# A change to a kernel

A Trainium2 kernel in raw Bass. Each change is traced through the code before it is run; then its result is given, and at the end why.

## The inputs

From the reference program:

~~~python
kernel_name = 'mk_seq_preln_d1_jaxref_r4_6f2c23'
~~~

The reference program's inputs, by name, type and shape:

~~~text
L0_attn_x: float32 [2, 2048, 256]
L0_attn_Wq: float32 [256, 256]
L0_attn_bq: float32 [256]
L0_attn_Wk: float32 [256, 256]
L0_attn_bk: float32 [256]
L0_attn_Wv: float32 [256, 256]
L0_attn_bv: float32 [256]
L0_attn_Wo: float32 [256, 256]
L0_attn_bo: float32 [256]
L0_ffn_gate_w: float32 [8, 256]
L0_ffn_up_w: float32 [8, 256, 256]
L0_ffn_up_b: float32 [8, 256]
L0_ffn_down_w: float32 [8, 256, 256]
L0_ffn_down_b: float32 [8, 256]
L0_ffn_sh_up_w: float32 [256, 256]
L0_ffn_sh_up_b: float32 [256]
L0_ffn_sh_down_w: float32 [256, 256]
L0_ffn_sh_down_b: float32 [256]
~~~

## The kernel

This version passes the check below. Parts that the changes do not touch are left out, as marked.

~~~python
from contextlib import ExitStack
import concourse.bass as bass
from concourse import mybir
P = 128
ALU = mybir.AluOpType
ACT = mybir.ActivationFunctionType
AX_X = mybir.AxisListType.X
F32 = mybir.dt.float32
F32R = mybir.dt.float32r
B, T, D = 2, 2048, 256
H, DH = 16, 16
NE = 8
HID = 256
TOK = 512
CH = TOK // P
NT = B * T // TOK
TPB = T // TOK
KC = D // P
HG = 4
NG = H // HG
HH = H // KC
SLOT = 32
# ... lines 23 to 67 stand in the diff
    with ExitStack() as ctx:
        def sb(name, shape, dtype=F32):
            return ctx.enter_context(nc.sbuf_tensor(name, shape, dtype))
        def sem(name):
            return ctx.enter_context(nc.semaphore(name))
# ... lines 73 to 76 left out
        down_hi = sb("down_hi", [P, NE + 1, KC, D], F32R)
        down_lo = sb("down_lo", [P, NE + 1, KC, D], F32R)
# ... lines 79 to 86 left out
        rank = sb("rank_sb", [P, CH, NE])
        select_f = sb("select_f", [P, NE])
        bqk = sb("bqk", [P, 2 * KC])
        bqk_minus = sb("bqk_minus", [P, 2 * KC])
# ... lines 91 to 97 stand in the diff
        q_map = xn_q[:, :].rearrange("p (k n) -> p k n", k=KC)
        xT_hi = sb("xT_hi", [P, KC, TOK], F32R)
        xT_lo = sb("xT_lo", [P, KC, TOK], F32R)
        q_diag = sb("q_diag", [P, 2, H, P])
        k_map = sb("k_map", [P, KC, TOK])
        k_tok = sb("k_tok", [P, CH, D])
        v_slot = sb("v_slot", [P, CH, H, SLOT])
        work = sb("work", [P, 2, TOK])
        state = sb("state", [P, 2, KC, HH * SLOT])
        carry = sb("carry", [P, 2, H, VW])
        o_slot = sb("o_slot", [P, TOK])
        den = sb("den", [P, H])
        rden = sb("rden", [P, H])
        o_tok = sb("o_tok", [P, D])
        oT_hi = sb("oT_hi", [P, KC, P], F32R)
        oT_lo = sb("oT_lo", [P, KC, P], F32R)
# ... lines 114 to 123 stand in the diff
        r_b = sb("r_b", [P, CH, NE])
        r_first = sb("r_first", [P, CH, NE])
        r_rest = sb("r_rest", [P, CH, NE])
        r_s = sb("r_s", [P, 8, CH])
        comb = sb("comb", [P, CH, SLOT])
        combT = sb("combT", [P, TOK], F32R)
        h = sb("h", [P, KC, TOK])
        h_hi = sb("h_hi", [P, KC, TOK], F32R)
        h_lo = sb("h_lo", [P, KC, TOK], F32R)
        ab = [ctx.enter_context(nc.psum_tensor(f"ab{i}", [P, TOK], F32)) for i in range(2)]
        ob = ctx.enter_context(nc.psum_tensor("ob", [P, TOK], F32))
        cb = ctx.enter_context(nc.psum_tensor("cb", [P, TOK], F32))
        zb = [ctx.enter_context(nc.psum_tensor(f"zb{i}", [P, TOK], F32)) for i in range(KC)]
        yb = [ctx.enter_context(nc.psum_tensor(f"yb{i}", [P, TOK], F32)) for i in range(KC)]
# ... lines 138 to 145 left out
        x_loaded = sem("x_loaded")
        ln1_stats, ln1_mean, ln1_var = sem("ln1_stats"), sem("ln1_mean"), sem("ln1_var")
        ln1_rstd, xn_ready, x_biased = sem("ln1_rstd"), sem("xn_ready"), sem("x_biased")
        ab_full = [sem(f"ab_full{i}") for i in range(2)]
        ab_free = [sem(f"ab_free{i}") for i in range(2)]
        ob_free = sem("ob_free")
        ob_logits, ob_logitsT = sem("ob_logits"), sem("ob_logitsT")
# ... lines 153 to 155 left out
        q_spread = [sem(f"q_spread{i}") for i in range(2)]
        state_ready = sem("state_ready")
        group_done = sem("group_done")
        den_ready, rden_ready = sem("den_ready"), sem("rden_ready")
        ln2_stats, ln2_mean, ln2_var = sem("ln2_stats"), sem("ln2_mean"), sem("ln2_var")
        ln2_rstd, x2n_ready = sem("ln2_rstd"), sem("x2n_ready")
        router = sem("router")
        router_exp = sem("router_exp")
        combT_ready = sem("combT_ready")
        z_full = sem("z_full")
# ... lines 166 to 200 stand in the diff
        NUM_ATT = len(mats)
        for e in range(NE + 1):
            mats.append((up_hi[:, e], up_lo[:, e], w_up[e]))
            mats.append((down_hi[:, e], down_lo[:, e], w_down[e]))
        def staged(n):
# ... lines 206 to 212 stand in the diff
        @block.sync
        def _(sp):
            x_rows = x.rearrange("(t c p) d -> t p c d", c=CH, p=P)
            out_rows = out.rearrange("(t c p) d -> t p c d", c=CH, p=P)
            consts = [(bqk[:, :], b_qk), (bvo[:, :, :], b_vo), (ident[:, :], ident_in), (causal[:, :], causal_in),
                      (select_f[:, :], select_in), (rank[:, :, :], rank_in), (bup[:, :], b_up)]
            def load_mat(n):
                if n >= NUM_STAGE:
                    sp.wait_ge(mat_lo, n - NUM_STAGE + 1)
# ... lines 222 to 244 stand in the diff
                load_mat(n)
            for dst, src in consts:
                sp.dma_start(dst, src).then_inc(const_loaded, 16)
            sp.wait_ge(zeroed, 1)
# ... lines 249 to 277 stand in the diff
        def _(pool):
            pool.memset(q_diag[:, :, :, :], 0.0)
            pool.memset(minus_half[:, :], -0.5)
# ... lines 281 to 283 left out
            pool.memset(state[:, :, :, :], 0.0)
            pool.memset(f32(combT[:, :]), 0.0).then_inc(zeroed, 1)
            pool.wait_ge(zeroed, 1)
# ... lines 287 to 315 stand in the diff
                pe.matmul(dst, w_hi, x_hi, start=first, stop=False)
                pe.matmul(dst, w_hi, x_lo, start=False, stop=False)
                return pe.matmul(dst, w_lo, x_hi, start=False, stop=last)
            def project(name, k, t):
                m = ATT_MATS.index(name.lower())
                bank_is_free(pe, (name, k), t)
                for kc in range(KC):
                    last = split_product(bank((name, k))[:, :], att_hi[m][:, kc, P * k:P * (k + 1)],
                                         att_lo[m][:, kc, P * k:P * (k + 1)], xT_hi[:, kc, :], xT_lo[:, kc, :],
                                         kc == 0, kc == KC - 1)
                last.then_inc(full_sem((name, k)), 1)
            def core(c, half, t):
# ... lines 328 to 336 stand in the diff
                    bank_is_free(pe, ("A", NG * c + g), t)
                    pe.matmul(bank(("A", NG * c + g))[:, :], k_map[:, k, P * c:P * (c + 1)],
                              q_diag[:, c % 2, HG * g:HG * (g + 1), :], start=True, stop=True)\
                        .then_inc(full_sem(("A", NG * c + g)), 1)
                if half == 0:
                    wait(pe, ob_free, OB_PER_TILE * t + c)
# ... lines 343 to 361 stand in the diff
                    core(c // 2, c % 2, t)
                    return
                if name in ("Q", "K"):
# ... lines 365 to 427 left out
                if name == "OT":
# ... lines 429 to 431 left out
                    for k in range(KC):
                        last = pe.transpose(dst[:, P * k:P * (k + 1)], o_tok[:, P * k:P * (k + 1)], ident[:, :])
                if name == "OP":
# ... lines 435 to 437 left out
                    for kc in range(KC):
                        last = split_product(dst[:, 0:D], oT_hi[:, kc, :], oT_lo[:, kc, :],
                                             att_hi[3][:, kc, :], att_lo[3][:, kc, :], kc == 0, kc == KC - 1)
                if name == "X2T":
                    wait(pe, x2n_ready, CH * t + c + 1)
                    bank_is_free(pe, product, t)
# ... lines 444 to 456 stand in the diff
                        last = split_product(zb[m][:, :], up_hi[:, e, kc, P * m:P * (m + 1)],
                                             up_lo[:, e, kc, P * m:P * (m + 1)], x2T_hi[:, t % 2, kc, :],
                                             x2T_lo[:, t % 2, kc, :], kc == 0, kc == KC - 1)
# ... lines 460 to 466 stand in the diff
            def share_broadcast(e, t):
                if e > 0:
                    wait(pe, h_scaled, KC * (NE * t + e))
                pe.matmul(cb[:, :], select[:, e:e + 1].to_broadcast([P, P]), combT[:, :],
                          start=True, stop=True).then_inc(cb_full, 1)
# ... lines 472 to 476 left out
            def down(e, t):
                for k in range(KC):
                    wait(pe, h_lo_ready, KC * (NE + 1) * t + KC * e + k + 1)
# ... lines 480 to 504 stand in the diff
                    if e <= NE and g % 2 == 0:
                        up(e, t_exp)
                        if e == 0:
                            share_transpose(t_exp)
                    if e <= NE and g % 2 == 1:
                        if e == 0:
                            wait(pe, combT_ready, t_exp + 1)
                        if e < NE:
                            share_broadcast(e, t_exp)
                        if e == 0:
# ... lines 515 to 533 stand in the diff
                act.wait_ge(stage_loaded[n % NUM_STAGE], 16 * (n // NUM_STAGE + 1))
                act.activation(mats[n][0], staged(n), ACT.Copy).then_inc(mat_hi, 1)
            def attention_product(name, c, t):
# ... lines 537 to 577 left out
                if name == "LG":
                    wait(act, ob_logits, t + 1)
                    bank_is_full(act, ("T", CH - 1), t)
                    act.activation(o_slot[0:NE, :], ob[0:NE, :], ACT.Copy).then_inc(ob_free, 1)
# ... lines 582 to 597 stand in the diff
                for m in range(KC):
                    if e < NE:
# ... lines 600 to 611 stand in the diff
                        continue
                    e = g // 2
                    if e <= NE and g % 2 == 0:
                        hidden(e, t_exp)
                        if e == 0:
                            wait(act, cb_full, CB_PER_TILE * t_exp + 1)
                            act.activation(combT[0:SLOT, :], cb[0:SLOT, :], ACT.Copy).then_inc(combT_ready, 1)
# ... lines 619 to 627 stand in the diff
                if n == 0:
                    act.wait_ge(const_loaded, 16 * 8)
# ... lines 630 to 641 stand in the diff
                return ap.unsqueeze(2).to_broadcast([P, CH, n])
            def norm_input(t):
# ... lines 644 to 664 stand in the diff
                product = (name, c)
                if name == "LN1":
                    wait(dve, xT_hi_ready, KC * t + c + 1)
                    dve.tensor_tensor(xT_lo[:, c, :], bank(product)[:, :], f32(xT_hi[:, c, :]),
                                      ALU.subtract).then_inc(free_sem(product), 1)
                if name in ("Q", "K"):
# ... lines 671 to 673 left out
                    dst = q_map if name == "Q" else k_map
                    dve.tensor_tensor(dst[:, c, :], work[:, 0, :], work[:, 1, :], ALU.add).then_inc(mapped, 1)
                if name == "V":
                    bank_is_full(dve, product, t)
                    if c == 0:
                        wait(dve, group_done, NG * CH * t)
                    dve.tensor_tensor(v_slot[:, 2 * c:2 * c + 2, :, 0:DH],
                                      bank(product)[:, :].rearrange("p (j h d) -> p j h d", j=2, h=H),
                                      bvo[:, 0:1, :].rearrange("p j (h d) -> p j h d", h=H).to_broadcast(
# ... lines 683 to 692 stand in the diff
                        wait(dve, group_done, NG * (CH * t + c))
                    bank_is_full(dve, product, t)
                    dst = slots((c + 1) % 2) if c < CH - 1 else carry[:, 1, :, :]
                    dve.tensor_tensor(dst, bank(product)[:, 0:H * VW].rearrange("p (h w) -> p h w", h=H),
                                      slots(c % 2), ALU.add).then_inc(free_sem(product), 1)
# ... lines 698 to 706 left out
                                          ALU.mult).then_inc(free_sem(("A", n)), 1)
# ... lines 708 to 718 left out
                if name == "OT":
                    wait(dve, oT_hi_ready, CH * t + c + 1)
                    dve.tensor_tensor(oT_lo[:, :, :], bank(product)[:, 0:D].rearrange("p (k n) -> p k n", k=KC),
                                      f32(oT_hi[:, :, :]), ALU.subtract).then_inc(free_sem(product), 1)
                if name == "OP":
                    n = CH * t + c + 1
                    bank_is_full(dve, product, t)
# ... lines 726 to 732 stand in the diff
                    dve.bn_stats(stats[:, c, :], x2[:, t % 2, c, :]).then_inc(ln2_stats, 1)
                    wait(dve, ln2_stats, n)
                    part_from_wait(dve)
                    dve.bn_aggr(mv[:, c, :], stats[:, c, :]).then_inc(ln2_mean, 1)
                    wait(dve, ln2_mean, n)
                    dve.tensor_scalar(var[:, c:c + 1], mv[:, c, 1:2], EPS_LN, None, ALU.add).then_inc(ln2_var, 1)
                if name == "X2T":
                    wait(dve, x2T_hi_ready, CH * t + c + 1)
                    dve.tensor_tensor(x2T_lo[:, t % 2, :, P * c:P * (c + 1)],
                                      bank(product)[:, 0:D].rearrange("p (k n) -> p k n", k=KC),
# ... lines 743 to 751 stand in the diff
                if c > 0:
# ... lines 753 to 803 stand in the diff
                        n = KC * ((NE + 1) * t + e) + m
                        wait(dve, h_ready, n + 1)
                        if m == 0:
                            wait(dve, cb_full, CB_PER_TILE * t + 2 + e)
                        ins = dve.tensor_tensor(h[:, m, :], cb[:, :], h[:, m, :], ALU.mult)
                        ins.then_inc(h_scaled, 1)
# ... lines 810 to 828 stand in the diff
                    add_residual(t_exp)
            dve.wait_ge(zeroed, 1)
            dve.memset(v_slot[:, :, :, DH:VW], 1.0)
            dve.memset(comb[:, :, 2 * NE:2 * NE + 1], 1.0).then_inc(slots_set, 1)
            dve.wait_ge(const_loaded, 16 * 8)
# ... lines 834 to 843 stand in the diff
    from concourse.bass_utils import run_bass_kernel_spmd as run
    a = {k: np.ascontiguousarray(v) for k, v in inputs.items()}
# ... lines 846 to 880 left out
~~~

## The check

Each version is built for the chip and then run in the instruction-level simulator with its race detector on. The run must end, and the outputs must be finite and agree with the reference within bounds. A version can fail by a data race, a semaphore race, a deadlock, NaN or inf, wrong values, a read of memory that it has not written, or a refusal by the build. The simulator fills memory that was never written with NaN and refuses most reads of bytes that still belong to an earlier tile.

## Change 1, to the kernel above

~~~diff
--- before.py
+++ after.py
@@ -23,45 +23,50 @@
 VW = DH + 1
 EPS_LN = 1e-5
 EPS_DEN = 1e-6
-GAPS = 20
-GAP_OF = {("LN1", k): 0 for k in range(KC)}
-GAP_OF.update({("Q", k): 1 for k in range(KC)})
-GAP_OF.update({("K", k): 1 for k in range(KC)})
-GAP_OF.update({("V", k): 2 for k in range(CH // 2)})
-GAP_OF.update({("KT", k): 3 for k in range(CH // 2)})
-CORE = 5
-def gap_products():
-    gaps = [[] for _ in range(GAPS)]
-    for (name, k), g in GAP_OF.items():
-        gaps[g].append((name, k))
-    for c in range(CH):
-        gaps[CORE + 2 * c].append(("U", c))
-    for g in range(CORE, GAPS):
-        for c in range(CH):
-            for name, after in (("X2T", 6), ("OP", 4), ("OT", 3), ("T", 2)):
-                if g == CORE + 2 * c + after:
-                    gaps[g].append((name, c))
-        for c in range(CH):
-            if g - CORE - 2 * c in (0, 1):
-                half = g - CORE - 2 * c
-                gaps[g].append(("CORE", 2 * c + half))
-    gaps[GAPS - 2].append(("LG", 0))
-    gaps[GAPS - 1].append(("LGT", 0))
-    return gaps
-GAP = gap_products()
-ORDER = []
-for _products in GAP:
-    for _name, _k in _products:
-        if _name == "CORE":
-            ORDER += [("A", 2 * _k), ("A", 2 * _k + 1)]
-        elif _name not in ("LG", "LGT"):
-            ORDER.append((_name, _k))
-INDEX = {product: n for n, product in enumerate(ORDER)}
-PER_BANK = len(ORDER) // 2
-assert len(ORDER) % 2 == 0
+GAP = [
+    [("CORE", 0), ("U", 0)],
+    [("CORE", 1)],
+    [("CORE", 2), ("T", 0), ("U", 1)],
+    [("CORE", 3), ("OT", 0)],
+    [("CORE", 4), ("OP", 0), ("T", 1), ("U", 2)],
+    [("CORE", 5), ("OT", 1)],
+    [("CORE", 6), ("X2T", 0), ("OP", 1), ("T", 2), ("U", 3)],
+    [("CORE", 7), ("OT", 2)],
+    [("X2T", 1), ("OP", 2), ("T", 3)],
+    [("OT", 3)],
+    [("X2T", 2), ("OP", 3), ("LN1", 0), ("LN1", 1)],
+    [("Q", 0)],
+    [("X2T", 3), ("Q", 1)],
+    [("LG", 0), ("K", 0)],
+    [("LGT", 0), ("K", 1)],
+    [("V", 0)],
+    [("V", 1)],
+    [("KT", 0)],
+    [("KT", 1)],
+    [],
+]
+GAPS = len(GAP)
+FRONT_ORDER = [p for products in GAP for p in products if p[0] in ("LN1", "Q", "K", "V", "KT")]
+BEFORE_LN1 = 9
+ROUTE_AT = 15
+def assign_banks():
+    bank_of, place, count, last = {}, {}, [0, 0], 1
+    for products in GAP:
+        for name, k in products:
+            if name in ("LG", "LGT"):
+                continue
+            for product in ([("A", 2 * k), ("A", 2 * k + 1)] if name == "CORE" else [(name, k)]):
+                last = k % 2 if product in FRONT_ORDER else 1 - last
+                bank_of[product] = last
+                place[product] = count[last]
+                count[last] += 1
+    return bank_of, place, count
+BANK, PLACE, PER_STEP = assign_banks()
+FIRST = {p: [q for q in FRONT_ORDER if BANK[q] == BANK[p]].index(p) for p in FRONT_ORDER}
+FIRST_COUNT = [len([q for q in FRONT_ORDER if BANK[q] == b]) for b in range(2)]
 ATT_MATS = ("q", "k", "v", "o")
 NUM_STAGE = 2
-CB_PER_TILE = 1 + NE + 2
+CB_PER_TILE = 1 + NE
 OB_PER_TILE = CH + 1
 ROUTER_STEPS = 23
 def build(nc, x, w_att, w_up, w_down, w_gate, b_qk, b_vo, b_up, b_down, ident_in, causal_in, select_in, rank_in, out):
@@ -91,7 +96,7 @@
         bvo = sb("bvo", [P, 2, D])
         bup = sb("bup", [P, (NE + 1) * KC])
         minus_half = sb("minus_half", [P, CH])
-        x_in = sb("x_in", [P, CH, D])
+        x_in = sb("x_in", [P, 2, CH, D])
         x2 = sb("x2", [P, 2, CH, D])
         xn_q = sb("xn_q", [P, CH * D])
         xn = xn_q[:, :].rearrange("p (c d) -> p c d", c=CH)
@@ -114,10 +119,10 @@
         x2n = sb("x2n", [P, D])
         x2T_hi = sb("x2T_hi", [P, 2, KC, TOK], F32R)
         x2T_lo = sb("x2T_lo", [P, 2, KC, TOK], F32R)
-        stats = sb("stats", [P, CH, 6])
-        mv = sb("mv", [P, CH, 2])
-        var = sb("var", [P, CH])
-        rstd = sb("rstd", [P, CH])
+        stats1, stats = sb("stats1", [P, CH, 6]), sb("stats", [P, CH, 6])
+        mv1, mv = sb("mv1", [P, CH, 2]), sb("mv", [P, CH, 2])
+        var1, var = sb("var1", [P, CH]), sb("var", [P, CH])
+        rstd1, rstd = sb("rstd1", [P, CH]), sb("rstd", [P, CH])
         r_e = sb("r_e", [P, CH, NE])
         r_p = sb("r_p", [P, CH, NE])
         r_a = sb("r_a", [P, CH, NE])
@@ -166,35 +171,43 @@
         h_ready = sem("h_ready")
         cb_full = sem("cb_full")
         h_scaled, h_hi_ready, h_lo_ready = sem("h_scaled"), sem("h_hi_ready"), sem("h_lo_ready")
-        down_done = sem("down_done")
+        down_done, y_summed = sem("down_done"), sem("y_summed")
+        out_full = sem("out_full")
         y_ready = sem("y_ready")
         out_ready = sem("out_ready")
         out_stored = sem("out_stored")
         def f32(ap):
             return ap.bitcast(F32)
-        primed = {id(s): n for s, n in ((y_ready, 1), (out_ready, 1), (cb_full, 1), (down_done, 1), (out_stored, 16))}
+        primed = {id(s): n for s, n in ((y_ready, 1), (out_ready, 1), (out_full, 1), (down_done, 1), (y_summed, 1),
+                                         (cb_full, 1), (out_stored, 16))}
         def wait(eng, s, value):
             if not (isinstance(value, int) and value <= 0):
                 eng.wait_ge(s, value + primed.get(id(s), 0))
         def part_from_wait(eng):
             eng.nop(nofuse=True)
         def bank(product):
-            return ab[INDEX[product] % 2]
+            return ab[BANK[product]]
+        def before(product, t):
+            b = BANK[product]
+            if product not in FRONT_ORDER:
+                return FIRST_COUNT[b] + PER_STEP[b] * t + PLACE[product]
+            if isinstance(t, int) and t <= 0:
+                return FIRST[product] if t == 0 else -1
+            return FIRST_COUNT[b] + PER_STEP[b] * (t - 1) + PLACE[product]
         def bank_is_free(eng, product, t):
-            n = INDEX[product]
-            wait(eng, ab_free[n % 2], PER_BANK * t + n // 2)
+            wait(eng, ab_free[BANK[product]], before(product, t))
         def bank_is_full(eng, product, t):
-            n = INDEX[product]
-            wait(eng, ab_full[n % 2], PER_BANK * t + n // 2 + 1)
+            if not (isinstance(t, int) and t < 0):
+                wait(eng, ab_full[BANK[product]], before(product, t) + 1)
         def consumed(eng, product, t):
-            n = INDEX[product]
-            wait(eng, ab_free[n % 2], PER_BANK * t + n // 2 + 1)
+            if not (isinstance(t, int) and t < 0):
+                wait(eng, ab_free[BANK[product]], before(product, t) + 1)
         def other_bank(product, earlier):
-            return INDEX[product] % 2 != INDEX[earlier] % 2
+            return BANK[product] != BANK[earlier]
         def full_sem(product):
-            return ab_full[INDEX[product] % 2]
+            return ab_full[BANK[product]]
         def free_sem(product):
-            return ab_free[INDEX[product] % 2]
+            return ab_free[BANK[product]]
         mats = [(att_hi[i][:, :, :], att_lo[i][:, :, :], w_att[i]) for i in range(3)]
         mats.append((gate_hi[:, :, :], gate_lo[:, :, :], w_gate))
         mats.append((att_hi[3][:, :, :], att_lo[3][:, :, :], w_att[3]))
@@ -206,7 +219,7 @@
             width = mats[n][2].shape[2]
             return stage[n % NUM_STAGE][:, 0:KC * width].rearrange("p (k n) -> p k n", k=KC)
         def mats_of_gap(g):
-            per = (len(mats) - NUM_ATT + GAPS - 3) // (GAPS - 2)
+            per = -(-(len(mats) - NUM_ATT) // (GAPS - 2))
             first = NUM_ATT + per * g
             return range(min(first, len(mats)), min(first + per, len(mats)))
         block = ctx.enter_context(nc.Block())
@@ -222,23 +235,36 @@
                     sp.wait_ge(mat_hi, n - NUM_STAGE + 1)
                 sp.dma_start(staged(n), mats[n][2]).then_inc(stage_loaded[n % NUM_STAGE], 16)
             def load_x(t):
-                sp.dma_start(x_in[:, :, :], x_rows[t]).then_inc(x_loaded, 16)
+                sp.dma_start(x_in[:, t % 2, :, :], x_rows[t]).then_inc(x_loaded, 16)
             def spread_q(t, c):
                 if c == 0:
                     wait(sp, mapped, 2 * KC * t + KC)
                     wait(sp, zeroed, 1)
                 wait(sp, group_done, NG * CH * t + NG * (c - 1))
-                for head in range(H):
-                    k, r = head // HH, DH * (head % HH)
-                    sp.dma_start(q_diag[r:r + DH, c % 2, head, :],
-                                 q_map[r:r + DH, k, P * c:P * (c + 1)]).then_inc(q_spread[c % 2], 16)
-            def attention(t):
-                for c in range(CH):
-                    spread_q(t, c)
+                for i in range(HH):
+                    sp.dma_start(q_diag[DH * i:DH * (i + 1), c % 2, :, :].rearrange(
+                        "p (k i) n -> p i k n", k=KC)[:, i, :, :],
+                        q_map[DH * i:DH * (i + 1), :, P * c:P * (c + 1)]).then_inc(q_spread[c % 2], 16)
+            def step(t_core, t_front, t_exp):
+                spread_q(t_core, 2)
+                spread_q(t_core, 3)
+                if t_front is not None:
+                    if not (isinstance(t_front, int) and t_front + 1 >= NT):
+                        consumed(sp, ("OP", CH - 1), t_core)
+                        load_x(t_front + 1)
+                    spread_q(t_front, 0)
+                    spread_q(t_front, 1)
+                if t_exp is not None:
+                    store(t_exp)
+            def store(t):
+                wait(sp, out_ready, 2 * (t + 1))
+                sp.dma_start(out_rows[t], x2[:, t % 2, :, :]).then_inc(out_stored, 16)
             sp.sem_inc(y_ready, 1)
             sp.sem_inc(out_ready, 1)
             sp.sem_inc(cb_full, 1)
             sp.sem_inc(down_done, 1)
+            sp.sem_inc(y_summed, 1)
+            sp.sem_inc(out_full, 1)
             sp.sem_inc(out_stored, 16)
             load_x(0)
             for n in range(2):
@@ -249,29 +275,26 @@
             sp.dma_start(h[:, 0, 0:D], b_down).then_inc(const_loaded, 16)
             for n in range(2, NUM_ATT):
                 load_mat(n)
+            load_x(1)
+            spread_q(0, 0)
+            spread_q(0, 1)
             for g in range(GAPS):
                 for n in mats_of_gap(g):
                     load_mat(n)
-                if g == 1:
-                    spread_q(0, 0)
-                    spread_q(0, 1)
-                if g == CORE + 1:
+                if g == 2:
                     spread_q(0, 2)
-                if g == CORE + 3:
+                if g == 4:
                     spread_q(0, 3)
-            def store(t):
-                wait(sp, out_ready, 2 * (t + 1))
-                sp.dma_start(out_rows[t], x2[:, t % 2, :, :]).then_inc(out_stored, 16)
-            def next_x(t):
-                consumed(sp, ("OP", CH - 1), t - 1)
-                load_x(t)
-            next_x(1)
-            with sp.Fori(1, NT - 1) as t:
-                attention(t)
-                next_x(t + 1)
-                store(t - 1)
-            attention(NT - 1)
-            store(NT - 2)
+                if g == 11:
+                    consumed(sp, ("OP", CH - 1), 0)
+                    load_x(2)
+                if g == 12:
+                    spread_q(1, 0)
+                    spread_q(1, 1)
+            with sp.Fori(1, NT - 2) as t:
+                step(t, t + 1, t - 1)
+            step(NT - 2, NT - 1, NT - 3)
+            step(NT - 1, None, NT - 2)
             store(NT - 1)
             wait(sp, out_stored, 16 * NT)
         @block.gpsimd
@@ -287,29 +310,37 @@
             def split_lo(n):
                 pool.wait_ge(mat_hi, n + 1)
                 pool.tensor_tensor(mats[n][1], staged(n), f32(mats[n][0]), ALU.subtract).then_inc(mat_lo, 1)
-            def attention_gap(g, t):
-                if g == 0:
-                    wait(pool, ln1_var, t + 1)
-                    pool.tensor_tensor(rstd[:, :], var[:, :], minus_half[:, :], ALU.pow).then_inc(ln1_rstd, 1)
-                    wait(pool, xn_ready, t + 1)
-                    pool.tensor_tensor(x_in[:, :, :], x_in[:, :, :],
-                                       bvo[:, 1:2, :].to_broadcast([P, CH, D]), ALU.add).then_inc(x_biased, 1)
-                for name, c in GAP[g]:
-                    if name == "OP":
-                        wait(pool, ln2_var, CH * t + c + 1)
-                        pool.tensor_tensor(rstd[:, c:c + 1], var[:, c:c + 1], minus_half[:, c:c + 1],
-                                           ALU.pow).then_inc(ln2_rstd, 1)
+            def input_rstd(t):
+                wait(pool, ln1_var, t + 1)
+                pool.tensor_tensor(rstd1[:, :], var1[:, :], minus_half[:, :], ALU.pow).then_inc(ln1_rstd, 1)
+            def bias_input(t):
+                wait(pool, xn_ready, t + 1)
+                pool.tensor_tensor(x_in[:, t % 2, :, :], x_in[:, t % 2, :, :],
+                                   bvo[:, 1:2, :].to_broadcast([P, CH, D]), ALU.add).then_inc(x_biased, 1)
+            def step(t_core, t_front, t_exp):
+                for g in range(GAPS):
+                    if g == BEFORE_LN1 and t_front is not None:
+                        input_rstd(t_front)
+                    if g == BEFORE_LN1 + 3 and t_front is not None:
+                        bias_input(t_front)
+                    for name, c in GAP[g]:
+                        if name == "OP" and t_core is not None:
+                            wait(pool, ln2_var, CH * t_core + c + 1)
+                            pool.tensor_tensor(rstd[:, c:c + 1], var[:, c:c + 1], minus_half[:, c:c + 1],
+                                               ALU.pow).then_inc(ln2_rstd, 1)
+                    if t_exp is None:
+                        for n in mats_of_gap(g):
+                            split_lo(n)
             for n in range(NUM_ATT):
                 split_lo(n)
                 if n == 0:
                     pool.wait_ge(const_loaded, 16 * 8)
-            for g in range(GAPS):
-                attention_gap(g, 0)
-                for n in mats_of_gap(g):
-                    split_lo(n)
-            with pool.Fori(1, NT) as t:
-                for g in range(GAPS):
-                    attention_gap(g, t)
+                    input_rstd(0)
+            bias_input(0)
+            step(0, 1, None)
+            with pool.Fori(1, NT - 1) as t:
+                step(t, t + 1, t - 1)
+            step(NT - 1, None, NT - 2)
         @block.tensor
         def _(pe):
             def split_product(dst, w_hi, w_lo, x_hi, x_lo, first, last):
@@ -328,9 +359,9 @@
                 groups = (2 * half, 2 * half + 1)
                 if half == 0:
                     if c % 2 == 0:
-                        wait(pe, q_spread[0], 16 * H * (2 * t + c // 2 + 1))
+                        wait(pe, q_spread[0], 16 * HH * (2 * t + c // 2 + 1))
                     else:
-                        wait(pe, q_spread[1], 16 * H * (2 * t + c // 2 + 1))
+                        wait(pe, q_spread[1], 16 * HH * (2 * t + c // 2 + 1))
                     wait(pe, mapped, 2 * KC * (t + 1))
                 for g in groups:
                     k = g * HG // HH
@@ -343,19 +374,21 @@
                     if c == 0:
                         wait(pe, router, ROUTER_STEPS * t)
                         wait(pe, state_ready, t + 1)
-                    elif other_bank(("A", NG * c), ("U", c - 1)):
+                    else:
                         consumed(pe, ("U", c - 1), t)
                 for g in groups:
                     k = g * HG // HH
+                    for i in range(HG):
+                        head = HG * g + i
+                        at = SLOT * (head % HH)
+                        pe.matmul(ob[SLOT * i:SLOT * (i + 1), P * g:P * (g + 1)], state[:, c % 2, k, at:at + SLOT],
+                                  q_diag[:, c % 2, head, :], start=g == 0, stop=False, skip_group_check=True)
+                for g in groups:
                     consumed(pe, ("A", NG * c + g), t)
                     for i in range(HG):
-                        head = HG * g + i
-                        dst = ob[SLOT * i:SLOT * (i + 1), P * g:P * (g + 1)]
-                        at = SLOT * (head % HH)
-                        pe.matmul(dst, state[:, c % 2, k, at:at + SLOT], q_diag[:, c % 2, head, :],
-                                  start=True, stop=False)
-                        last = pe.matmul(dst, v_slot[:, c, head, :], work[:, g % 2, P * i:P * (i + 1)],
-                                         start=False, stop=True)
+                        last = pe.matmul(ob[SLOT * i:SLOT * (i + 1), P * g:P * (g + 1)],
+                                         v_slot[:, c, HG * g + i, :], work[:, g % 2, P * i:P * (i + 1)],
+                                         start=False, stop=True, skip_group_check=True)
                     last.then_inc(group_done, 1)
             def attention_product(name, c, t):
                 if name == "CORE":
@@ -444,13 +477,15 @@
                     for k in range(KC):
                         last = pe.transpose(dst[:, P * k:P * (k + 1)], x2n[:, P * k:P * (k + 1)], ident[:, :])
                 last.then_inc(full_sem(product), 1)
-            def attention_gap(g, t):
+            def attention_gap(g, t_core, t_front):
                 for name, c in GAP[g]:
-                    attention_product(name, c, t)
+                    t = t_front if (name, c) in FRONT_ORDER else t_core
+                    if t is not None:
+                        attention_product(name, c, t)
             def up(e, t):
                 for m in range(KC):
                     if e == 0:
-                        wait(pe, y_ready, KC * t)
+                        wait(pe, out_ready, 2 * t)
                     else:
                         wait(pe, h_ready, KC * ((NE + 1) * t + e - 1) + m + 1)
                     for kc in range(KC):
@@ -460,7 +495,7 @@
                     last.then_inc(z_full, 1)
             def share_transpose(t):
                 wait(pe, router, ROUTER_STEPS * (t + 1))
-                wait(pe, out_ready, 2 * t)
+                wait(pe, down_done, NE * t)
                 for j in range(CH):
                     last = pe.transpose(cb[0:SLOT, P * j:P * (j + 1)], comb[:, j, :], ident[:, :])
                 last.then_inc(cb_full, 1)
@@ -480,25 +515,30 @@
                     for m in range(KC):
                         last = split_product(yb[m][:, :], down_hi[:, e, k, P * m:P * (m + 1)],
                                              down_lo[:, e, k, P * m:P * (m + 1)], h_hi[:, k, :], h_lo[:, k, :],
-                                             False, e == NE and k == KC - 1)
+                                             False, False)
                 last.then_inc(down_done, 1)
+            def down_last(t):
+                wait(pe, h_lo_ready, KC * (NE + 1) * (t + 1))
+                for m in range(KC):
+                    for k in range(KC):
+                        last = split_product(yb[m][:, :], down_hi[:, NE, k, P * m:P * (m + 1)],
+                                             down_lo[:, NE, k, P * m:P * (m + 1)], h_hi[:, k, :], h_lo[:, k, :],
+                                             False, k == KC - 1)
+                    last.then_inc(y_summed, 1)
             def out_transpose(t):
                 for j in range(2):
-                    wait(pe, y_ready, KC * (t + 1))
                     if j == 0:
-                        wait(pe, h_scaled, KC * NE * (t + 1))
-                    else:
-                        wait(pe, out_ready, 2 * t + 1)
+                        wait(pe, h_ready, KC * (NE + 1) * (t + 1))
                     for i in range(2):
                         for k in range(KC):
+                            wait(pe, y_ready, KC * t + k + 1)
                             at = P * (2 * j + i)
-                            last = pe.transpose(cb[:, D * i + P * k:D * i + P * (k + 1)], h[:, k, at:at + P],
+                            last = pe.transpose(zb[j][:, D * i + P * k:D * i + P * (k + 1)], h[:, k, at:at + P],
                                                 ident[:, :])
-                    last.then_inc(cb_full, 1)
-            def step(t_att, t_exp):
+                    last.then_inc(out_full, 1)
+            def step(t_core, t_front, t_exp):
                 for g in range(GAPS):
-                    if t_att is not None:
-                        attention_gap(g, t_att)
+                    attention_gap(g, t_core, t_front)
                     if t_exp is None:
                         continue
                     e = g // 2
@@ -515,19 +555,21 @@
                             down_bias(t_exp)
                         if e > 0:
                             down(e - 1, t_exp)
-                    if g == GAPS - 2:
-                        down(NE, t_exp)
-                if t_exp is not None:
-                    out_transpose(t_exp)
+                    if g == GAPS - 1:
+                        down_last(t_exp)
+                        out_transpose(t_exp)
             pe.wait_ge(const_loaded, 16 * 8)
             pe.wait_ge(slots_set, 1)
-            step(0, None)
+            for name, c in FRONT_ORDER:
+                attention_product(name, c, 0)
+            step(0, 1, None)
             pe.wait_ge(mat_lo, len(mats))
             pe.wait_ge(small_lo, 1)
             pe.wait_ge(small_hi, 2)
-            with pe.Fori(1, NT) as t:
-                step(t, t - 1)
-            step(None, NT - 1)
+            with pe.Fori(1, NT - 1) as t:
+                step(t, t + 1, t - 1)
+            step(NT - 1, None, NT - 2)
+            step(None, None, NT - 1)
         @block.scalar
         def _(act):
             def split_hi(n):
@@ -582,16 +624,18 @@
                 if name == "LGT":
                     wait(act, router, ROUTER_STEPS * t + 2)
                     act.activation(r_e[:, :, :], r_a[:, :, :], ACT.Exp).then_inc(router_exp, 1)
-            def attention_gap(g, t):
+            def attention_gap(g, t_core, t_front):
                 for name, c in GAP[g]:
-                    attention_product(name, c, t)
+                    t = t_front if (name, c) in FRONT_ORDER else t_core
+                    if t is not None:
+                        attention_product(name, c, t)
             def hidden(e, t):
                 for m in range(KC):
                     wait(act, z_full, KC * ((NE + 1) * t + e) + m + 1)
                     if e > 0:
                         wait(act, h_lo_ready, KC * ((NE + 1) * t + e - 1) + m + 1)
                     else:
-                        wait(act, cb_full, CB_PER_TILE * t)
+                        wait(act, out_full, 2 * t)
                     act.activation(h[:, m, :], zb[m][:, :], ACT.Silu,
                                    bias=bup[:, KC * e + m:KC * e + m + 1]).then_inc(h_ready, 1)
             def hidden_hi(e, t):
@@ -600,12 +644,14 @@
                         wait(act, h_scaled, KC * (NE * t + e) + m + 1)
                     else:
                         wait(act, h_ready, KC * ((NE + 1) * t + e) + m + 1)
-                    wait(act, down_done, (NE + 1) * t + e)
+                    if e == 0:
+                        wait(act, y_summed, KC * t)
+                    else:
+                        wait(act, down_done, NE * t + e)
                     act.activation(h_hi[:, m, :], h[:, m, :], ACT.Copy).then_inc(h_hi_ready, 1)
-            def step(t_att, t_exp):
+            def step(t_core, t_front, t_exp):
                 for g in range(GAPS):
-                    if t_att is not None:
-                        attention_gap(g, t_att)
+                    attention_gap(g, t_core, t_front)
                     if t_exp is None:
                         for n in mats_of_gap(g):
                             split_hi(n)
@@ -619,9 +665,9 @@
                     if e <= NE and g % 2 == 1:
                         hidden_hi(e, t_exp)
                 if t_exp is not None:
-                    wait(act, down_done, (NE + 1) * (t_exp + 1))
                     wait(act, h_lo_ready, KC * (NE + 1) * (t_exp + 1))
                     for m in range(KC):
+                        wait(act, y_summed, KC * t_exp + m + 1)
                         act.activation(h[:, m, :], yb[m][:, :], ACT.Copy).then_inc(y_ready, 1)
             for n in range(NUM_ATT):
                 split_hi(n)
@@ -630,12 +676,15 @@
                     act.activation(select[:, :], select_f[:, :], ACT.Copy).then_inc(small_hi, 1)
                     act.activation(bdown_hi[:, :], h[:, 0, 0:D], ACT.Copy).then_inc(small_hi, 1)
             act.wait_ge(slots_set, 2)
-            step(0, None)
+            for name, c in FRONT_ORDER:
+                attention_product(name, c, 0)
+            step(0, 1, None)
             act.wait_ge(small_lo, 1)
             act.wait_ge(zeroed, 1)
-            with act.Fori(1, NT) as t:
-                step(t, t - 1)
-            step(None, NT - 1)
+            with act.Fori(1, NT - 1) as t:
+                step(t, t + 1, t - 1)
+            step(NT - 1, None, NT - 2)
+            step(None, None, NT - 1)
         @block.vector
         def _(dve):
             def per_token(ap, n):
@@ -644,21 +693,20 @@
                 wait(dve, x_loaded, 16 * (t + 1))
                 wait(dve, ln1_rstd, t)
                 for c in range(CH):
-                    last = dve.bn_stats(stats[:, c, :], x_in[:, c, :])
+                    last = dve.bn_stats(stats1[:, c, :], x_in[:, t % 2, c, :])
                 last.then_inc(ln1_stats, 1)
                 wait(dve, ln1_stats, t + 1)
                 part_from_wait(dve)
                 for c in range(CH):
-                    last = dve.bn_aggr(mv[:, c, :], stats[:, c, :])
+                    last = dve.bn_aggr(mv1[:, c, :], stats1[:, c, :])
                 last.then_inc(ln1_mean, 1)
                 wait(dve, ln1_mean, t + 1)
-                wait(dve, ln2_rstd, CH * t)
-                dve.tensor_scalar(var[:, :], mv[:, :, 1], EPS_LN, None, ALU.add).then_inc(ln1_var, 1)
+                dve.tensor_scalar(var1[:, :], mv1[:, :, 1], EPS_LN, None, ALU.add).then_inc(ln1_var, 1)
                 wait(dve, ln1_rstd, t + 1)
-                wait(dve, q_spread[0], 32 * H * t)
-                wait(dve, q_spread[1], 32 * H * t)
+                wait(dve, q_spread[0], 32 * HH * t)
+                wait(dve, q_spread[1], 32 * HH * t)
                 for c in range(CH):
-                    last = dve.tensor_scalar(xn[:, c, :], x_in[:, c, :], mv[:, c, 0:1], rstd[:, c:c + 1],
+                    last = dve.tensor_scalar(xn[:, c, :], x_in[:, t % 2, c, :], mv1[:, c, 0:1], rstd1[:, c:c + 1],
                                              ALU.subtract, ALU.mult)
                 last.then_inc(xn_ready, 1)
             def attention_product(name, c, t):
@@ -683,10 +731,6 @@
                                           [P, 2, H, DH]), ALU.add).then_inc(free_sem(product), 1)
                 if name == "U":
                     if c == 0:
-                        consumed(dve, ("U", CH - 1), t - 1)
-                        wait(dve, group_done, NG * CH * t)
-                        dve.tensor_copy(slots(0), carry[:, (t % TPB + TPB - 1) // TPB, :, :])\
-                            .then_inc(state_ready, 1)
                         wait(dve, state_ready, t + 1)
                     else:
                         consumed(dve, ("U", c - 1), t)
@@ -726,7 +770,7 @@
                     if c == 0:
                         wait(dve, x_biased, t + 1)
                         wait(dve, out_stored, 16 * (t - 1))
-                    dve.tensor_tensor(x2[:, t % 2, c, :], bank(product)[:, 0:D], x_in[:, c, :],
+                    dve.tensor_tensor(x2[:, t % 2, c, :], bank(product)[:, 0:D], x_in[:, t % 2, c, :],
                                       ALU.add).then_inc(free_sem(product), 1)
                     consumed(dve, product, t)
                     part_from_wait(dve)
@@ -743,9 +787,14 @@
                                       f32(x2T_hi[:, t % 2, :, P * c:P * (c + 1)]),
                                       ALU.subtract).then_inc(free_sem(product), 1)
                 if name == "LGT":
-                    route(t)
+                    wait(dve, ob_logitsT, t + 1)
+                    route(0, t)
             def slots(i):
                 return state[:, i, :, :].rearrange("p k (h s) -> p (k h) s", s=SLOT)[:, :, 0:VW]
+            def take_state(t):
+                consumed(dve, ("U", CH - 1), t - 1)
+                wait(dve, group_done, NG * CH * t)
+                dve.tensor_copy(slots(0), carry[:, (t % TPB + TPB - 1) // TPB, :, :]).then_inc(state_ready, 1)
             def norm_residual(c, t):
                 n = CH * t + c + 1
                 wait(dve, ln2_rstd, n)
@@ -753,51 +802,61 @@
                     bank_is_full(dve, ("X2T", c - 1), t)
                 dve.tensor_scalar(x2n[:, :], x2[:, t % 2, c, :], mv[:, c, 0:1], rstd[:, c:c + 1],
                                   ALU.subtract, ALU.mult).then_inc(x2n_ready, 1)
-            def route(t):
-                done = [0]
+            def route(part, t):
+                done = [0, 2, 8, 16][part:part + 1]
                 def then(ins):
                     done[0] += 1
                     ins.then_inc(router, 1)
                     wait(dve, router, ROUTER_STEPS * t + done[0])
                 lgT = ob[:, 0:CH * NE].rearrange("p (c e) -> p c e", c=CH)
                 m, s, rs, p1, at1, p2, at2, tot = (r_s[:, i, :] for i in range(8))
-                wait(dve, ob_logitsT, t + 1)
-                then(dve.tensor_reduce(m, lgT, AX_X, ALU.max))
-                then(dve.tensor_tensor(r_a[:, :, :], lgT, per_token(m, NE), ALU.subtract))
-                wait(dve, router_exp, t + 1)
-                then(dve.tensor_reduce(s, r_e[:, :, :], AX_X, ALU.add))
-                then(dve.reciprocal(rs, s))
-                then(dve.tensor_tensor(r_p[:, :, :], r_e[:, :, :], per_token(rs, NE), ALU.mult))
-                then(dve.tensor_reduce(p1, r_p[:, :, :], AX_X, ALU.max))
-                then(dve.tensor_tensor(r_b[:, :, :], r_p[:, :, :], per_token(p1, NE), ALU.is_equal))
-                then(dve.tensor_tensor(r_b[:, :, :], r_b[:, :, :], rank[:, :, :], ALU.mult))
-                then(dve.tensor_reduce(at1, r_b[:, :, :], AX_X, ALU.max))
-                then(dve.tensor_tensor(r_first[:, :, :], r_b[:, :, :], per_token(at1, NE), ALU.is_equal))
-                then(dve.scalar_tensor_tensor(out=r_rest[:, :, :], in0=r_first[:, :, :], scalar=-2.0,
-                                              in1=r_p[:, :, :], op0=ALU.mult, op1=ALU.add))
-                then(dve.tensor_reduce(p2, r_rest[:, :, :], AX_X, ALU.max))
-                then(dve.tensor_tensor(r_b[:, :, :], r_rest[:, :, :], per_token(p2, NE), ALU.is_equal))
-                then(dve.tensor_tensor(r_b[:, :, :], r_b[:, :, :], rank[:, :, :], ALU.mult))
-                then(dve.tensor_reduce(at2, r_b[:, :, :], AX_X, ALU.max))
-                then(dve.tensor_tensor(r_b[:, :, :], r_b[:, :, :], per_token(at2, NE), ALU.is_equal))
-                then(dve.tensor_tensor(r_b[:, :, :], r_b[:, :, :], r_first[:, :, :], ALU.add))
-                then(dve.tensor_tensor(r_b[:, :, :], r_b[:, :, :], r_p[:, :, :], ALU.mult))
-                then(dve.scalar_tensor_tensor(out=tot, in0=p1, scalar=1e-20, in1=p2, op0=ALU.add, op1=ALU.add))
-                then(dve.reciprocal(rs, tot))
-                then(dve.tensor_tensor(r_b[:, :, :], r_b[:, :, :], per_token(rs, NE), ALU.mult))
-                wait(dve, cb_full, CB_PER_TILE * (t - 1) + 1)
-                then(dve.tensor_copy(comb[:, :, 0:NE].bitcast(F32R), r_b[:, :, :]))
-                then(dve.tensor_tensor(comb[:, :, NE:2 * NE].bitcast(F32R), r_b[:, :, :], comb[:, :, 0:NE],
-                                       ALU.subtract))
-                assert done[0] == ROUTER_STEPS
-            def attention_gap(g, t):
-                if g == 0:
-                    norm_input(t)
-                for c in range(CH):
-                    if g == CORE + 2 * c + 5:
-                        norm_residual(c, t)
+                if part == 0:
+                    then(dve.tensor_reduce(m, lgT, AX_X, ALU.max))
+                    then(dve.tensor_tensor(r_a[:, :, :], lgT, per_token(m, NE), ALU.subtract))
+                if part == 1:
+                    wait(dve, router_exp, t + 1)
+                    then(dve.tensor_reduce(s, r_e[:, :, :], AX_X, ALU.add))
+                    then(dve.reciprocal(rs, s))
+                    then(dve.tensor_tensor(r_p[:, :, :], r_e[:, :, :], per_token(rs, NE), ALU.mult))
+                    then(dve.tensor_reduce(p1, r_p[:, :, :], AX_X, ALU.max))
+                    then(dve.tensor_tensor(r_b[:, :, :], r_p[:, :, :], per_token(p1, NE), ALU.is_equal))
+                    then(dve.tensor_tensor(r_b[:, :, :], r_b[:, :, :], rank[:, :, :], ALU.mult))
+                if part == 2:
+                    then(dve.tensor_reduce(at1, r_b[:, :, :], AX_X, ALU.max))
+                    then(dve.tensor_tensor(r_first[:, :, :], r_b[:, :, :], per_token(at1, NE), ALU.is_equal))
+                    then(dve.scalar_tensor_tensor(out=r_rest[:, :, :], in0=r_first[:, :, :], scalar=-2.0,
+                                                  in1=r_p[:, :, :], op0=ALU.mult, op1=ALU.add))
+                    then(dve.tensor_reduce(p2, r_rest[:, :, :], AX_X, ALU.max))
+                    then(dve.tensor_tensor(r_b[:, :, :], r_rest[:, :, :], per_token(p2, NE), ALU.is_equal))
+                    then(dve.tensor_tensor(r_b[:, :, :], r_b[:, :, :], rank[:, :, :], ALU.mult))
+                    then(dve.tensor_reduce(at2, r_b[:, :, :], AX_X, ALU.max))
+                    then(dve.tensor_tensor(r_b[:, :, :], r_b[:, :, :], per_token(at2, NE), ALU.is_equal))
+                if part == 3:
+                    then(dve.tensor_tensor(r_b[:, :, :], r_b[:, :, :], r_first[:, :, :], ALU.add))
+                    then(dve.tensor_tensor(r_b[:, :, :], r_b[:, :, :], r_p[:, :, :], ALU.mult))
+                    then(dve.scalar_tensor_tensor(out=tot, in0=p1, scalar=1e-20, in1=p2, op0=ALU.add, op1=ALU.add))
+                    then(dve.reciprocal(rs, tot))
+                    then(dve.tensor_tensor(r_b[:, :, :], r_b[:, :, :], per_token(rs, NE), ALU.mult))
+                    wait(dve, cb_full, CB_PER_TILE * (t - 1) + 1)
+                    then(dve.tensor_copy(comb[:, :, 0:NE].bitcast(F32R), r_b[:, :, :]))
+                    then(dve.tensor_tensor(comb[:, :, NE:2 * NE].bitcast(F32R), r_b[:, :, :], comb[:, :, 0:NE],
+                                           ALU.subtract))
+                    assert done[0] == ROUTER_STEPS
+            def attention_gap(g, t_core, t_front):
+                if g == 0 and t_core is not None:
+                    take_state(t_core)
+                if g == BEFORE_LN1 and t_front is not None:
+                    norm_input(t_front)
                 for name, c in GAP[g]:
-                    attention_product(name, c, t)
+                    t = t_front if (name, c) in FRONT_ORDER else t_core
+                    if t is not None:
+                        attention_product(name, c, t)
+                if g + 1 < GAPS and t_core is not None:
+                    for name, c in GAP[g + 1]:
+                        if name == "X2T":
+                            norm_residual(c, t_core)
+                if ROUTE_AT <= g < ROUTE_AT + 3 and t_core is not None:
+                    route(1 + g - ROUTE_AT, t_core)
             def scale_and_lo(e, t):
                 for m in range(KC):
                     if e < NE:
@@ -810,19 +869,21 @@
                 for m in range(KC):
                     n = KC * ((NE + 1) * t + e) + m
                     wait(dve, h_hi_ready, n + 1)
-                    wait(dve, down_done, (NE + 1) * t + e)
+                    if e == 0:
+                        wait(dve, y_summed, KC * t)
+                    else:
+                        wait(dve, down_done, NE * t + e)
                     dve.tensor_tensor(h_lo[:, m, :], h[:, m, :], f32(h_hi[:, m, :]),
                                       ALU.subtract).then_inc(h_lo_ready, 1)
             def add_residual(t):
                 for j in range(2):
-                    wait(dve, cb_full, CB_PER_TILE * t + 2 + NE + j)
+                    wait(dve, out_full, 2 * t + j + 1)
                     at = x2[:, t % 2, 2 * j:2 * j + 2, :]
-                    dve.tensor_tensor(at, cb[:, :].rearrange("p (j d) -> p j d", j=2), at,
+                    dve.tensor_tensor(at, zb[j][:, :].rearrange("p (j d) -> p j d", j=2), at,
                                       ALU.add).then_inc(out_ready, 1)
-            def step(t_att, t_exp):
+            def step(t_core, t_front, t_exp):
                 for g in range(GAPS):
-                    if t_att is not None:
-                        attention_gap(g, t_att)
+                    attention_gap(g, t_core, t_front)
                     if t_exp is not None and g // 2 <= NE and g % 2 == 1:
                         scale_and_lo(g // 2, t_exp)
                 if t_exp is not None:
@@ -834,10 +895,14 @@
             dve.tensor_scalar(bqk_minus[:, :], bqk[:, :], -1.0, None, ALU.mult).then_inc(slots_set, 1)
             dve.wait_ge(small_hi, 2)
             dve.tensor_tensor(bdown_lo[:, :], h[:, 0, 0:D], f32(bdown_hi[:, :]), ALU.subtract).then_inc(small_lo, 1)
-            step(0, None)
-            with dve.Fori(1, NT) as t:
-                step(t, t - 1)
-            step(None, NT - 1)
+            norm_input(0)
+            for name, c in FRONT_ORDER:
+                attention_product(name, c, 0)
+            step(0, 1, None)
+            with dve.Fori(1, NT - 1) as t:
+                step(t, t + 1, t - 1)
+            step(NT - 1, None, NT - 2)
+            step(None, None, NT - 1)
 def kernel(**inputs):
     import numpy as np
     import concourse.bacc as bacc
~~~

### Trace

1. Hunks in order.
- Constants: `GAP` becomes a literal table; `assign_banks` gives `BANK`, `PLACE`, `PER_STEP`, `FIRST`, `FIRST_COUNT`; `CB_PER_TILE` goes from 11 to 9.
- Buffers: `x_in` gets two slots; new `stats1`, `mv1`, `var1`, `rstd1`.
- Semaphores: new `y_summed`, `out_full`, both primed with 1; `before` feeds `bank_is_free`, `bank_is_full`, `consumed`.
- `mats_of_gap` ceiling rewritten.
- SP: `load_x` slot `t % 2`, 8 instead of 16 DMAs per `spread_q`, `step`, `load_x(1)` in the prologue.
- Pool: `input_rstd`, `bias_input`, `step`.
- PE: `core` issues the state products for both groups first, `start=g == 0`; `attention_gap` takes two tile numbers; `down_last`; `out_transpose` into `zb[j]`.
- ACT and DVE: the same split of tile numbers, `take_state`, `route` in four parts, `add_residual` from `zb`.

2. Early loads: can `load_x(0)` and `load_x(1)` be in flight together, so that `wait(dve, x_loaded, 16 * (t + 1))` at t=0 is met by a mixture? The Trainium skill's DMA page warns of exactly that when two DMAs share one semaphore. SP reaches `load_x(1)` only after `load_mat(3)` and `load_mat(4)`, and `load_mat(3)` waits `mat_lo` for 2. Pool runs `split_lo(0)`, then `input_rstd(0)`, which waits `ln1_var`, and only then `split_lo(1)`. `ln1_var` follows DVE's own wait on `x_loaded`. So the first load has been waited for before the second is issued. For later tiles `load_x(t+2)` waits `consumed(sp, ("OP", CH - 1), t)`; DVE does that OP in gap 10, behind `norm_input(t+1)` in gap 9. Ordered.

3. `x_in` slot reuse: load 2 overwrites slot 0. OP 3 of tile 0 is the last reader on DVE, and OP 0 waited `x_biased`, which covers Pool's add. No hole.

4. `q_spread`: destination `[16, KC, 128]` for heads i and 8+i, source `q_map[16i:16i+16, :, ...]`, same shape. Head k*8+i takes rows 16i of map k, as removed. Eight DMAs of 16 per chunk give `16 * HH` per trip, two trips per parity per tile, so `32 * HH * t` in `norm_input` agrees. Reissue to one parity waits for `group_done` of chunk c-2. Counts match.

5. `core` accumulation in `ob`. Half 0: g=0 writes `ob[32i:32i+32, 0:128]` with start, clearing the whole bank's bits in quadrant i. g=1 has start false over columns 128:256, whose bits are clear, so it overwrites. The `v_slot` products then add. Half 1 (g=2,3) finds columns 256:512 still clear and overwrites too, as the skill's PSUM page allows for groups in disjoint columns. No other printed `ob` product lies between CORE 2c and 2c+1. Values are right.

6. `zb` and `h` at the end of an expert pass: `out_transpose` waits all `h_ready`, so ACT has read both `zb`. The next `up(0)` waits `out_ready` 2t and `hidden` waits `out_full` 2t before rewriting `h`. `y_summed` is counted KC per tile and `down_done` NE per tile; `hidden_hi` and `scale_and_lo` use those figures. `cb_full` is 1 + 8 = 9 per tile. These close.

7. Bank table by hand, `last` starting at 1.
- Gap 0: A0→0, A1→1, U0→0. Gap 1: A2→1, A3→0.
- Gap 2: A4→1, A5→0, T0→1, U1→0. Gap 3: A6→1, A7→0, OT0→1.
- Gap 4: A8→0, A9→1, OP0→0, T1→1, U2→0. Gap 5: A10→1, A11→0, OT1→1.
- Gap 6: A12→0, A13→1, X2T0→0, OP1→1, T2→0, U3→1. Gap 7: A14→0, A15→1, OT2→0.
- Gap 8: X2T1→1, OP2→0, T3→1. Gap 9: OT3→0.
- Gap 10: X2T2→1, OP3→0, LN1 0→0, LN1 1→1. Gap 11: Q0→0. Gap 12: X2T3→1, Q1→1.
- Then K0, V0, KT0→0 and K1, V1, KT1→1.

Bank 1 in order: A1, A2, A4, T0, A6, OT0, A9, T1, A10, OT1 (places 0 to 9), A13 10, OP1 11, U3 12, A15 13, X2T1 14, T3 15, X2T2 16, LN1 1 at 17, X2T3 at 18, then Q1, K1, V1, KT1 up to 22. `PER_STEP` is 23 for each bank and `FIRST_COUNT` 5.

8. First trip: the prologue frees 5 on each bank. Step 0 runs core 0 and front 1. X2T3 waits 5 + 18 = 23 on `ab_free[1]`; the frees before it are 5 plus places 0 to 17, which is 23. Met. Middle trip t=3: wait 5 + 69 + 18 = 92, frees 5 + 69 + 18 = 92. Met, because LN1 1 of tile 4 supplies place 17.

9. Last core trip, `step(NT - 1, None, NT - 2)` with NT = 8: is every place still filled? In `attention_gap`, `t = t_front if (name, c) in FRONT_ORDER else t_core` yields None for LN1, and `if t is not None` skips it on PE, ACT and DVE. `before` for a core product stays `FIRST_COUNT[b] + PER_STEP[b] * t + PLACE[product]`. So `bank_is_free(pe, ("X2T", 3), 7)` waits for 5 + 161 + 18 = 184. Frees available: 5 + 23·7 = 166 from earlier, plus places 0 to 16, giving 183. LN1 1's free never comes, `ab_free` is not in `primed`, and no printed line adds a substitute.

10. Can anything supply the missing one? Later bank 1 products in that step are Q1, K1, V1, KT1, all front and all skipped. X2T3's own free by `x2T_lo` needs its full semaphore, which PE would raise only after this wait. PE therefore stops in gap 12, before LG 0. ACT and DVE then wait on X2T3's fullness, whose count is also one too high (185 against at most 184). The other core products of the last step all precede LN1 in their bank, so X2T3 is the only one hit.

11. Other places, briefly: `rstd1`/`var1` separate the two layer norms, so the removed `ln2_rstd` wait in `norm_input` guarded a buffer no longer shared. `route` steps count 2, 6, 8, 7, in total 23, with starts 0, 2, 8, 16 matching. `take_state` keeps both removed waits. The lines for K and for `down_bias` are left out and not judged.

12. Weighing: races looked for in `x_in`, `x_loaded`, `ob`, `zb` and `q_diag` were each closed. What remains is certain on every schedule: in the last tile PE waits for 184 on a semaphore that stops at 183. The forecast is a hang in the run, in the peeled step without a front.

Verdict before the run: it deadlocks (chance of passing: 3 in 100).

### Result

The version deadlocked.

~~~text
DeadlockException: Deadlock detected!
simulate(): machine quiescent with 35 timeline(s) still parked — deadlock:
  core 0 I-2362: parked on SemWait { wait: SyncWait { sync_type: semaphore, id: 119, ant_name: Some("ab_free1"), wait_mode: sem_ge_imm, wait_value: Some(184), wait_reg: None }, receive_overhead_ns: 29 }
  core 0 I-3480: parked on SemWait { wait: SyncWait { sync_type: semaphore, id: 117, ant_name: Some("ab_full1"), wait_mode: sem_ge_imm, wait_value: Some(185), wait_reg: None }, receive_overhead_ns: 8 }
~~~

## Trying a fix

Steps 9 and 10 found this: PE's `ab_free1` wait for 184 and the `ab_full1` wait for 185 both count the skipped `("LN1", 1)` at place 17. `before` must leave out front products placed earlier in the bank when the core tile is NT - 1. The printed message names only two of 35 parked timelines.

~~~diff
--- before.py
+++ after.py
@@ -191,5 +191,8 @@
             b = BANK[product]
             if product not in FRONT_ORDER:
-                return FIRST_COUNT[b] + PER_STEP[b] * t + PLACE[product]
+                skipped = 0
+                if isinstance(t, int) and t == NT - 1:
+                    skipped = len([q for q in FRONT_ORDER if BANK[q] == b and PLACE[q] < PLACE[product]])
+                return FIRST_COUNT[b] + PER_STEP[b] * t + PLACE[product] - skipped
             if isinstance(t, int) and t <= 0:
                 return FIRST[product] if t == 0 else -1
~~~

Only X2T 3 of tile 7 changes: its free wait becomes 183, met by the free of X2T 2, and its full and consumed waits become 184. All three count through `before`, and tile 7 is a plain int in the peeled step, so loop trips keep their counts. The main risk is a wrong value or a late race that the hang hid, since no output was compared; the routing and the last expert pass now run for the first time. Chance of passing: 85 in 100.

The patched version passed the check.

The run confirms that the `ab_free` and `ab_full` counts of the last core step now close, and the outputs agree; the patched version was not run on a chip. The patch cures the fault, since 183 is the free of X2T 2, and gives up no overlap. Moving both LN1 products after X2T 3 in `GAP` would not do alone: Q 0 stands in gap 11, ahead of X2T 3, and reads the `xT_hi` and `xT_lo` that they give. The forecast's "the routing and the last expert pass now run for the first time" is wrong for routing: tiles 0 to 6 had already been routed.

## Why change 1 failed

The rule comes from the code: a count computed by `before` can be met only if every product that it counts is really issued, or something else gives the missing increment. `step(NT - 1, None, NT - 2)` issues no front product, yet the formula still counted one.

In the kernel before the change, each tile's pass ran all its products, so `PER_BANK * t + n // 2` had no holes.

A chip would hang too (not run): the Trainium skill's page on debugging hangs lists unsatisfiable semaphore waits as a cause.

The trace in hindsight. Step 9 decided it, resting on the bank table of step 7, which recounts correctly (23 places per bank, LN1 1 at 17, X2T3 at 18).

Step 10 is false in one phrase, "ACT and DVE then wait on X2T3's fullness". The printed DVE branch waits `x2T_hi_ready` for `CH * t + c + 1`, which is 32, so DVE is held behind ScalarE and not on `ab_full1`. The ScalarE X2T branch is left out, so that half was a guess; the 185 wait in the message fits it.

The hang settled the bank count only. The closures on `x_in`, `ob`, `zb` and `q_diag` rest on the code and on the patched version, which differs only in `before` and passed the check.

To carry over. When semaphore thresholds come from a product's place in a static schedule, recount them for each peeled first or last step that skips some of those products, because every wait on the same semaphore for a product placed after the skipped ones still counts them.
